# A change to a kernel

A Trainium2 kernel in raw Bass for eight cores. Each change is traced through the code before it is run; then its result is given, and at the end why.

## The inputs

From the reference program:

~~~python
kernel_name = 'mk_prb_d2_jaxref_r8_466ff4'
~~~

The reference program's inputs, by name, type and shape, before any split over the cores:

~~~text
L0_attn_u: float32 [2, 1024, 256]
L0_attn_W_in: float32 [256, 1288]
L0_attn_conv_w: float32 [768, 4]
L0_attn_conv_b: float32 [768]
L0_attn_dt_bias: float32 [8]
L0_attn_A_log: float32 [8]
L0_attn_D_param: float32 [8]
L0_attn_norm_w: float32 [512]
L0_attn_W_out: float32 [512, 256]
L0_ffn_w_gate_up: float32 [2048, 256]
L0_ffn_w_proj: float32 [256, 1024]
L1_attn_W_qkv: float32 [768, 256]
L1_attn_b_qkv: float32 [768]
L1_attn_W_out: float32 [256, 256]
L1_attn_b_out: float32 [256]
L1_ffn_weight: float32 [256, 256]
L1_ffn_bias: float32 [256]
L1_ffn_ln_gamma: float32 [256]
L1_ffn_ln_beta: float32 [256]
~~~

## The kernel

This version passes the check below. Parts that the changes do not touch are left out, as marked.

~~~python
from contextlib import ExitStack
import concourse.bass as bass
from concourse import mybir
F32 = mybir.dt.float32
BF16 = mybir.dt.bfloat16
F16 = mybir.dt.float16
ALU = mybir.AluOpType
ACT = mybir.ActivationFunctionType
AX = mybir.AxisListType
P = 128
B, L, D = 2, 1024, 256
NCORES = 8
KD = D // P
SPAN = 512
SPANS = L // SPAN
TT = SPAN // P
NT = L // P
DI, DS, NH, HD, TAPS = 512, 128, 8, 64, 4
CONV = DI + 2 * DS
NXC, NZ = CONV // P, DI // P
FH = 1024
NJ = FH // P
GROUP = 64
# ... lines 24 to 99 left out
QK_COLS = [2 * QS, SPAN, SPAN]
HSUM, YSUM = 2 * P, 2 * P + TT
FILLERS = [
# ... lines 103 to 109 stand in the diff
     ([("second", 0, 2), ("proj", 1, 1), ("proj", 1, 2)], [("proj", 1, 3)] + [("mix", 1, i) for i in range(TT)])],
]
FILLER_WORK = [
    [([], [("turn", 1, 0)]),
     ([("dt", 1, 0)], [("conv", 1, 0)]),
     ([("conv", 1, 1)], []),
     ([], [("proj", 0, 0)])],
    [([], []),
     ([], [("turnq", 0, 0)]),
# ... lines 119 to 125 stand in the diff
    + [("turnq", 1, 0), ("look", 0, 2), ("look", 0, 3), ("q", 1, 0)]
    + [("look", 0, 4), ("second", 1, 0), ("look", 0, 5), ("k", 1, 1)]
    + [("look", 0, 6), ("look", 0, 7), ("second", 1, 1), ("k", 1, 2)]
# ... lines 129 to 133 left out
def build(nc, u, W_in, conv_w, conv_b, dt_bias, A_log, D_param, norm_w, W_out0, w_gate_up, w_proj,
          W_qkv, b_qk, b_v, W_out1, b_out1, w_ffn, b_ffn, gamma, beta, own, unseen1, unseen2, out):
    with ExitStack() as ctx:
        def sb(name, shape, dt=F32):
            return ctx.enter_context(nc.sbuf_tensor(name, shape, dt))
        def sem(name):
            return ctx.enter_context(nc.semaphore(name))
# ... lines 141 to 143 left out
        wo0 = sb("wo0", [P, NZ, D])
        wqkvT = sb("wqkvT", [P, KD, 3 * D])
        xd_mem = sb("xd_mem", [P, NZ * SPAN])
# ... lines 147 to 158 left out
        mhalf = sb("mhalf", [P, NT])
        all_ones = sb("all_ones", [P, P])
        cw = sb("cw", [P, NXC, TAPS])
        cb = sb("cb", [P, NXC])
        nw = sb("nw", [P, NZ])
        dpar = sb("dpar", [P, NZ])
# ... lines 165 to 171 left out
        x = sb("x", [P, NT, D])
        xn = sb("xn", [P, TT, D])
# ... lines 174 to 181 left out
        raw = [arena_a[:, m * NXC * (SPAN + 3):(m + 1) * NXC * (SPAN + 3)].rearrange(
            "p (i t) -> p i t", i=NXC) for m in range(2)]
        cv = arena_a[:, 2 * NXC * (SPAN + 3):].rearrange("p (i t) -> p i t", i=NXC)
        prob = [xs_mem[:, SPAN * n:SPAN * (n + 1)] for n in range(NPROB)]
        decay = [arena_b[:, 1024 * k:1024 * (k + 1)].rearrange("p (h l) -> p h l", h=NH) for k in range(2)]
        edec = [arena_b[:, 1024 * (2 + k):1024 * (3 + k)].rearrange("p (h l) -> p h l", h=NH) for k in range(2)]
        bca = [arena_b[:, 1024 * (4 + k):1024 * (5 + k)].rearrange("p (h l) -> p h l", h=NH) for k in range(2)]
        yf = arena_b[:, 6144:8192].rearrange("p (i t) -> p i t", i=NZ)
# ... lines 190 to 195 left out
        vext = arena_c[:, :].rearrange("p (t h c) -> p t h c", t=NT, h=AH)
        xs = xs_mem[:, :].rearrange("p (i t) -> p i t", i=NXC)
# ... lines 198 to 201 left out
        zs = zs_mem[:, :].rearrange("p (i t) -> p i t", i=NZ)
        xd = xd_mem[:, :].rearrange("p (i t) -> p i t", i=NZ)
# ... lines 204 to 212 left out
        btok, gm = arena_d[:, 0:128], arena_d[:, 128:256]
        xw, sdec = arena_d[:, 768:1280], arena_d[:, 1280:1792]
        state = arena_d[:, 1792:2816].rearrange("p (m e) -> p m e", m=2)
        yv = arena_d[:, 2816:3328].rearrange("p (i t) -> p i t", i=NZ)
        ysq = arena_d[:, 3328:3840].rearrange("p (i t) -> p i t", i=NZ)
# ... lines 218 to 227 left out
        dtv = h32[:, :, 0:P]
        dtok = sb("dtok", [P, TT, 2 * NH])
        stats = sb("stats", [P, NT, 6])
# ... lines 231 to 236 stand in the diff
        mm = ctx.enter_context(nc.psum_tensor("mm", [P, 4, 512], F32))
        bank_t = ctx.enter_context(nc.psum_tensor("bank_t", [P, 512], F32))
        bank_g = ctx.enter_context(nc.psum_tensor("bank_g", [P, 512], F32))
        bank_y = ctx.enter_context(nc.psum_tensor("bank_y", [P, 512], F32))
        bank_s = ctx.enter_context(nc.psum_tensor("bank_s", [P, 512], F32))
        acum_d = nc.dram_tensor("acum_d", [NT, NH * P], F32).ap()
# ... lines 243 to 246 left out
def setup_weights(nc, g):
    sem = g.sem
# ... lines 249 to 255 left out
    scale = [half_words(m) for m in (g.arena_b[:, 6144:7168], g.arena_b[:, 7168:8192], g.arena_a[:, 5138:6162])]
    quantised_to = [g.wguT[:, 0, :], g.wguT[:, 1, :], g.wpT[:, :, :].rearrange("p j d -> p (j d)")]
    sum_banks = [g.bank_t, g.bank_y, g.bank_s, g.bank_g]
# ... lines 259 to 280 left out
    def load(sp, x_loaded):
# ... lines 282 to 286 left out
        sp.dma_start(g.win[:, :, 0:2 * DI + 2 * DS + NH], g.W_in.rearrange("(k p) n -> p k n", p=P)).then_inc(ld_win, 16)
# ... lines 288 to 312 left out
    def constants(pool):
# ... lines 314 to 316 left out
        pool.memset(g.win[:, :, 2 * DI + 2 * DS + NH:], 0.0).then_inc(cleared, 1)
# ... lines 318 to 338 left out
    def to_bf16(act, p):
        act.wait_ge(ld_gu[p], 16)
        nc.scalar.copy(wb[p], stage[p]).then_inc(wb_ready[p], 1)
# ... lines 342 to 344 left out
    def first_root(pool):
        pool.wait_ge(first_var, 1)
        nc.gpsimd.tensor_tensor(g.rstd[:, 0:TT], g.veps[:, 0:TT], g.mhalf[:, 0:TT], ALU.pow).then_inc(first_rstd, 1)
    def signed_scale(dve, p):
        dve.wait_ge(guarded, p + 1)
        dve.wait_ge(sign_ready, p + 1)
        nc.vector.tensor_tensor(signed[p], signed[p], scale[p], ALU.mult).then_inc(sized, 1)
# ... lines 352 to 355 left out
    def sizes(act, p):
        act.wait_ge(ld_gu[p], 16)
        nc.scalar.activation(size[p], stage[p], ACT.Abs, scale=2.0).then_inc(size_ready, 1)
    def signs(act, p):
        nc.scalar.activation(signed[p], stage[p], ACT.Sign).then_inc(sign_ready, 1)
    def means(act, p):
        for n in range(4 * p, 4 * (p + 1)):
            act.wait_ge(sums_ready, n + 1)
            nc.scalar.activation(scale[p][:, 512 * (n % 4):512 * (n % 4 + 1)], sum_banks[n % 4][:, :], ACT.Copy,
                                 scale=0.5 / GROUP).then_inc(scale_ready, 1)
    def scaled_outputs(act):
        for i in range(NZ):
            nc.scalar.activation(g.wo0[:, i, :], g.wo0[:, i, :], ACT.Copy, scale=g.nw[:, i:i + 1]).then_inc(wo0_scaled, 1)
# ... lines 369 to 388 left out
    def banks_read(pe):
        pe.wait_ge(f_ready, 2)
        pe.wait_ge(bo_ready, 1)
        pe.wait_ge(wo0_scaled, NZ)
    def keep(dve, p):
        dve.wait_ge(scale_ready, 4 * (p + 1))
        nc.vector.tensor_scalar(scale[p], scale[p], 1e-8, None, ALU.max).then_inc(guarded, 1)
        dve.wait_ge(guarded, p + 1)
        nc.vector.tensor_tensor(size[p], size[p], scale[p], ALU.is_gt).then_inc(kept, 1)
    def straight_through(engine, ops, p):
        engine.wait_ge(kept, p + 1)
        engine.wait_ge(sized, p + 1)
        ops.tensor_tensor(signed[p], size[p], signed[p], ALU.mult).then_inc(joined, 1)
# ... lines 402 to 415 left out
    def rates(dve):
        dve.wait_ge(aexp_ready, 1)
        nc.vector.tensor_scalar(g.nega[:, :], aexp, -1.0, None, ALU.mult).then_inc(nega_ready, 1)
# ... lines 419 to 422 left out
    def ffn_weights(dve):
        dve.wait_ge(fsum_full, 1)
        nc.vector.tensor_scalar(fhalf, g.bank_s[:, 0:1], 0.5 / (D * D), 0.5e-5, ALU.mult, ALU.add).then_inc(f_ready, 1)
        nc.vector.tensor_scalar(fneg, g.bank_s[:, 0:1], -0.5 / (D * D), -0.5e-5, ALU.mult, ALU.add).then_inc(f_ready, 1)
# ... lines 427 to 436 left out
def layer_norm_stats(nc, dve, g, src, norm_no, s, ln_stat, ln_var):
    for i in range(TT):
        nc.vector.bn_stats(g.stats[:, TT * s + i, :], src[:, i, :]).then_inc(ln_stat, 1)
    for i in range(TT):
        dve.wait_ge(ln_stat, 2 * TT * norm_no + i + 1)
        nc.vector.bn_aggr(g.mv[:, TT * s + i, :], g.stats[:, TT * s + i, :]).then_inc(ln_stat, 1)
    dve.wait_ge(ln_stat, 2 * TT * (norm_no + 1))
    cols = slice(TT * s, TT * (s + 1))
    nc.vector.tensor_scalar(g.veps[:, cols], g.mv[:, cols, 1], 1e-5, None, ALU.add).then_inc(ln_var, 1)
def layer_norm_apply(nc, dve, g, src, norm_no, s, ln_rstd, xn_ready):
    dve.wait_ge(ln_rstd, norm_no + 1)
    for i in range(TT):
        t = TT * s + i
        nc.vector.tensor_scalar(g.xn[:, i, :], src[:, i, :], g.mv[:, t, 0:1], g.rstd[:, t:t + 1],
                                ALU.subtract, ALU.mult).then_inc(xn_ready, 1)
def one_sequence(nc, m):
    g = type("Mem", (), m)
    sem = g.sem
    x_loaded, x_out = [sem("x_loaded0"), sem("x_loaded1")], sem("x_out")
    setup = setup_weights(nc, g)
    ln_stat, ln_var, ln_rstd, xn_ready = sem("ln_stat"), sem("ln_var"), sem("ln_rstd"), sem("xn_ready")
# ... lines 458 to 464 left out
    conv_first, conv_tap, xs_ready, halo_ready = (
        sem("conv_first"), sem("conv_tap"), sem("xs_ready"), sem("halo_ready"))
    decay_rel, decay_ready, edec_ready, wend_diff, wend_exp = (
# ... lines 468 to 475 stand in the diff
    hsq_ready, hacc_ready = sem("hsq_ready"), sem("hacc_ready")
    ysq_ready, ysq2_ready, yacc_ready = sem("ysq_ready"), sem("ysq2_ready"), sem("yacc_ready")
# ... lines 478 to 493 left out
    order = [("turn", 0, k) for k in range(KD)] + [("dt", 0, 0)] + [("conv", 0, i) for i in range(NXC)]
    for span in range(SPANS):
        order += [("z", span, i) for i in range(NZ)]
# ... lines 497 to 502 left out
    ring = ["dve" if kind in ("up", "proj", "mix", "q", "k", "look") else "act" for kind, _, _ in order]
# ... lines 504 to 510 left out
    def filled(engine, tile):
        engine.wait_ge(mm_full, place[tile] + 1)
# ... lines 513 to 516 left out
        before = [n for n in range(place[tile]) if slot_of(n) == slot_of(place[tile])]
# ... lines 518 to 527 left out
        use = turns.index((what, n))
# ... lines 529 to 533 left out
    bank_t, bank_g, bank_y, bank_s, mm = g.bank_t, g.bank_g, g.bank_y, g.bank_s, g.mm
# ... lines 535 to 537 left out
    with nc.Block() as block:
        @block.sync
        def _(sp):
            setup.load(sp, x_loaded)
            for s in range(SPANS):
                sp.wait_ge(acum_ready, s + 1)
                for cc in range(TT):
                    sp.dma_start(g.acum_d[TT * s + cc, :].rearrange("(h t) -> h t", h=NH),
                                 g.dtv[VW * cc:VW * cc + NH, 1, :]).then_inc(acum_stored[cc], 16)
# ... lines 547 to 586 left out
            for s in range(SPANS):
                if s:
                    sp.wait_ge(yv_ready, NZ * NT)
# ... lines 590 to 592 left out
                if s == 0:
                    sp.wait_ge(xs_ready, NXC * SPANS)
# ... lines 595 to 611 left out
        def _(pool):
# ... lines 613 to 631 left out
            def norm_root(norm_no, s):
                inverse_root(norm_no + 1, slice(TT * s, TT * s + TT), g.veps, g.rstd, ln_var, ln_rstd)
            setup.constants(pool)
            setup.first_root(pool)
            norm_root(0, 1)
            setup.value_bias(pool)
            setup.small_products(pool)
# ... lines 639 to 644 stand in the diff
                for cc in range(TT):
                    c = TT * s + cc
                    if cc:
# ... lines 648 to 650 left out
                    if s:
                        heads = slice(HG * cc, HG * (cc + 1))
                        pool.wait_ge(xs_ready, NXC * SPANS)
# ... lines 654 to 663 left out
            filled(pool, ("proj", SPANS - 1, TT - 1))
# ... lines 665 to 671 left out
            def last_root(part):
                tiles = LAST_TILES[part]
                inverse_root(3 + part, slice(TT + tiles.start, TT + tiles.stop), g.veps, g.rstd, ln_var, ln_rstd)
# ... lines 675 to 688 left out
            pool.wait_ge(y_full, NT)
            for f in range(TT):
                if f == 0:
                    pool.wait_ge(ln_rstd, 2 + len(LAST_TILES))
# ... lines 693 to 699 left out
        def _(act):
            def decay_exponents(c, heads):
                cc, s = c % TT, c // TT
                act.wait_ge(bca_loaded[c % 2], 16 * (c // 2 + 1))
                act.wait_ge(dtok_ready, s + 1)
                if c >= 2:
                    act.wait_ge(y_full, c - 1)
                for h in heads:
                    nc.scalar.activation(g.decay[c % 2][:, h, :], g.bca[c % 2][:, h, :], ACT.Relu, scale=-1.0,
                                         bias=g.dtok[:, cc, h:h + 1]).then_inc(decay_rel, 1)
            def decay_to_end(c):
                act.wait_ge(wend_diff, c + 1)
                if c:
                    act.wait_ge(xw_ready, c)
# ... lines 714 to 717 left out
            def decay_between(c):
                act.wait_ge(decay_rel, NH * (c + 1))
                nc.scalar.activation(g.decay[c % 2], g.decay[c % 2], ACT.Exp, scale=-1.0).then_inc(decay_ready, 1)
            def decay_from_start(c):
                act.wait_ge(bca_loaded[c % 2], 16 * (c // 2 + 1))
                if c >= 2:
                    act.wait_ge(y_full, c - 1)
                nc.scalar.activation(g.edec[c % 2], g.bca[c % 2], ACT.Exp).then_inc(edec_ready, 1)
            def take_first_high():
                act.wait_ge(xnT_ready, KD)
                for k in range(KD):
                    nc.scalar.copy(g.xhi[:, k, :], bank_of(("turn", 0, k))).then_inc(act_read, 1)
            def take_turned(s, k):
                tile = ("turn", s, k)
# ... lines 732 to 735 left out
                nc.scalar.copy(g.xnT[:, k, :], bank_of(tile)).then_inc(xnT_ready, 1)
                if k == KD - 1:
                    for kk in range(KD):
                        nc.scalar.copy(g.xhi[:, kk, :], bank_of(("turn", s, kk))).then_inc(act_read, 1)
            def take_dt(s):
# ... lines 741 to 745 left out
                nc.scalar.activation(g.dtv[:, 1, :], bank_of(tile)[:, 0:P], ACT.Abs, bias=g.dtb[:, 0:1]).then_inc(dt_act, 1)
                nc.scalar.activation(g.dtv[:, 0, :], bank_of(tile)[:, 0:P], ACT.Relu, bias=g.dtb[:, 0:1]).then_inc(act_read, 1)
                act.wait_ge(dt_act, 3 * s + 1)
                nc.scalar.activation(g.dtv[:, 1, :], g.dtv[:, 1, :], ACT.Exp, scale=-1.0).then_inc(dt_act, 1)
                act.wait_ge(dt_act, 3 * s + 2)
                nc.scalar.activation(g.dtv[:, 1, :], g.dtv[:, 1, :], ACT.Ln, bias=1.0).then_inc(dt_act, 1)
            def take_conv(s, i):
                tile = ("conv", s, i)
                filled(act, tile)
                if s:
                    act.wait_ge(xs_ready, NXC * s)
                nc.scalar.copy(g.raw[s % 2][:, i, 3:3 + SPAN], bank_of(tile)).then_inc(conv_first, 1)
                nc.scalar.activation(g.cv[:, i, :], bank_of(tile), ACT.Identity, bias=g.cb[:, i:i + 1],
                                     scale=g.cw[:, i, 3:4]).then_inc(act_read, 1)
            def take_turned1(s, k):
                tile = ("turn1", s, k)
                filled(act, tile)
                if k == 0:
                    filled(act, ("up", SPANS - 1, NJ - 1))
                    act.wait_ge(xs_ready, NXC * SPANS)
                nc.scalar.copy(xn_of(g, s)[:, k, :], bank_of(tile)).then_inc(act_read, 1)
            def take_own(s, _):
# ... lines 768 to 770 left out
                nc.scalar.copy(g.xqT[:, s, :, :], bank).then_inc(xqT_ready, 1)
                for kk in range(KD):
                    last = nc.scalar.activation(g.xgf[:, s, kk, :], bank[:, kk, :], ACT.Identity, bias=g.bet[:, kk:kk + 1],
                                                scale=g.gam[:, kk:kk + 1])
# ... lines 775 to 779 left out
                nc.scalar.copy(g.xghi[:, s, :, :], g.xgf[:, s, :, :]).then_inc(xghi_ready, 1)
            def take_values(t):
                act.wait_ge(v_const, 2)
                act.wait_ge(v_full, t + 1)
                nc.scalar.copy(g.vext[:, t, :, 0:AD], (bank_g, bank_y)[t % 2][:, 0:D].rearrange(
                    "p (h d) -> p h d", d=AD)).then_inc(v_read, 1)
            def second_part(s, idx):
# ... lines 787 to 789 left out
                nc.scalar.copy(qkp(g, idx, 1)[:, 0:n], g.hsq[:, qn % 2, 0:n]).then_inc(q2_ready, 1)
            def take_qk(s, idx):
                tile, qn, n = ("k" if idx else "q", s, idx), 3 * s + idx, QK_COLS[idx]
                filled(act, tile)
                if s:
                    act.wait_ge(qk_stored[idx], 16 * (3 if idx else 6) * s)
                if idx == 0:
                    for f in range(2):
                        last = nc.scalar.activation(qkp(g, idx, 0)[:, QS * f:QS * (f + 1)], bank_of(tile)[:, QS * f:QS * (f + 1)],
                                                    ACT.Identity, bias=g.bqk[:, f:f + 1])
                else:
                    last = nc.scalar.activation(qkp(g, idx, 0), bank_of(tile), ACT.Identity, bias=g.bqk[:, 1 + idx:2 + idx])
                last.then_inc(q1_ready, 1)
            take = {"turn": take_turned, "dt": lambda s, _: take_dt(s), "conv": take_conv,
# ... lines 804 to 823 left out
            setup.means(act, 2)
            take_conv(0, 4)
            setup.signs(act, 2)
# ... lines 827 to 837 stand in the diff
                        act.wait_ge(yf_ready, TT * s)
# ... lines 839 to 850 stand in the diff
                        act.wait_ge(yv_ready, NZ * TT * s)
                    else:
                        act.wait_ge(setup.bv_full, 1)
                    nc.scalar.activation(g.xd[:, i, :], g.xs[:, i, :], ACT.Copy, scale=g.dpar[:, i:i + 1]).then_inc(xd_ready, 1)
                def high_part(j):
                    hn = NJ * s + j
                    h_made(act, hn)
                    if s and j == 0:
                        filled(act, ("proj", s - 1, TT - 1))
                    nc.scalar.copy(g.hhi[:, j, :], g.h32[:, hn % 3, :]).then_inc(hhi_ready, 1)
# ... lines 861 to 872 left out
                for j in range(NJ):
                    hn = NJ * s + j
                    filled(act, ("gate", s, j))
                    if hn >= 2:
                        h_made(act, hn - 2)
                    nc.scalar.activation(g.hsil[:, hn % 2, :], bank_of(("gate", s, j)), ACT.Silu).then_inc(act_read, 1)
# ... lines 879 to 889 stand in the diff
                    act.wait_ge(yf_ready, c + 1)
                    if c:
                        act.wait_ge(ysq2_ready, c)
                    nc.scalar.activation(g.ysq[:, :, :], g.yf[:, :, P * (c % TT):P * (c % TT + 1)], ACT.Square).then_inc(ysq_ready, 1)
                for cc in range(TT):
                    if s == 0:
                        fill_in(FILLERS[s][cc][0])
                    if cc + 1 < TT:
                        decay_to_end(TT * s + cc + 1)
# ... lines 899 to 904 stand in the diff
                    fill_in(FILLERS[s][cc][1])
                    if s and cc == 0:
                        for i in range(NZ):
# ... lines 908 to 917 left out
            def exponentials(n):
# ... lines 919 to 923 left out
                nc.scalar.activation(g.prob[n % NPROB][:, 0:width], score_banks[n % 3][:, 0:width], ACT.Exp,
                                     scale=1.0 / 4.0).then_inc(exp_done, 1)
            def take_sums(c):
# ... lines 927 to 929 left out
                nc.scalar.copy(g.osb[:, c % 2, :], bank_s[:, QS * (c % TT):QS * (c % TT + 1)]).then_inc(osb_ready, 1)
# ... lines 931 to 938 left out
        def _(dve):
            def layer_norm(norm_no, s, src):
                layer_norm_stats(nc, dve, g, src, norm_no, s, ln_stat, ln_var)
                layer_norm_apply(nc, dve, g, src, norm_no, s, ln_rstd, xn_ready)
            def span_of_x(s):
                return g.x[:, TT * s:TT * (s + 1), :]
            wide_h = [P, NH, HD]
            def low_turned(s):
                for k in range(KD):
                    evacuated(dve, ("turn", s, k))
                    nc.vector.tensor_tensor(g.xlo[:, k, :], g.xnT[:, k, :], g.xhi[:, k, :], ALU.subtract).then_inc(xlo_ready, 1)
            def step_sizes(s):
# ... lines 951 to 954 left out
                nc.vector.tensor_scalar(g.dtv[:, 0, :], g.dtv[:, 2, :], g.nega[:, 0:1], None, ALU.mult).then_inc(dt_ready, 1)
                dve.wait_ge(dt_ready, 2 * s + 2)
                nc.vector.tensor_tensor_scan(g.dtv[:, 1, :], g.all_ones[:, :], g.dtv[:, 0, :], 0.0, ALU.mult, ALU.add).then_inc(acum_ready, 1)
            def convolve(s, i):
                cn = NXC * s + i
                evacuated(dve, ("conv", s, i))
                dve.wait_ge(conv_first, cn + 1)
                if i == 0 and s:
                    nc.vector.tensor_copy(g.raw[1][:, :, 0:3], g.raw[0][:, :, SPAN:SPAN + 3]).then_inc(halo_ready, 1)
                    dve.wait_ge(halo_ready, s)
                for w in range(TAPS - 1):
                    if w:
                        dve.wait_ge(conv_tap, 3 * cn + w)
                    nc.vector.scalar_tensor_tensor(
                        out=g.cv[:, i, :], in0=g.raw[s % 2][:, i, w:w + SPAN], scalar=g.cw[:, i, w:w + 1],
                        in1=g.cv[:, i, :], op0=ALU.mult, op1=ALU.add).then_inc(conv_tap, 1)
            def convolve_pair(first):
# ... lines 972 to 975 left out
                for w in range(TAPS - 1):
                    for m, i in enumerate(pair):
                        if w:
                            dve.wait_ge(conv_tap, 3 * first + 2 * (w - 1) + m + 1)
                        nc.vector.scalar_tensor_tensor(
                            out=g.cv[:, i, :], in0=g.raw[0][:, i, w:w + SPAN], scalar=g.cw[:, i, w:w + 1],
                            in1=g.cv[:, i, :], op0=ALU.mult, op1=ALU.add).then_inc(conv_tap, 1)
# ... lines 983 to 988 left out
            def add_projected(s, i):
                t, tile = TT * s + i, ("proj", s, i)
# ... lines 991 to 993 left out
                nc.vector.scalar_tensor_tensor(out=g.x[:, t, :], in0=bank_of(tile)[:, 0:D], scalar=g.rss[:, TT + i:TT + i + 1],
                                               in1=g.x[:, t, :], op0=ALU.mult, op1=ALU.add).then_inc(dve_read, 1)
            def add_mixed(s, i):
# ... lines 997 to 1000 left out
                nc.vector.scalar_tensor_tensor(out=g.x[:, t, :], in0=bank_of(tile)[:, 0:D], scalar=g.rss[:, i:i + 1],
                                               in1=g.x[:, t, :], op0=ALU.mult, op1=ALU.add).then_inc(dve_read, 1)
            def gate_output(c):
                s, cc = divmod(c, TT)
                dve.wait_ge(y_full, c + 1)
                if c:
                    dve.wait_ge(yf_ready, c)
                dve.wait_ge(xd_ready, NZ * (s + 1))
                nc.vector.tensor_tensor(g.yv[:, :, :], bank_y[:, :].rearrange("p (i t) -> p i t", i=NZ),
                                        g.xd[:, :, P * cc:P * (cc + 1)], ALU.add).then_inc(yv_ready, NZ)
                dve.wait_ge(yv_ready, NZ * (c + 1))
                if s and cc == 0:
                    filled(dve, ("mix", s - 1, TT - 1))
                nc.vector.tensor_tensor(g.yf[:, :, P * cc:P * (cc + 1)], g.yv[:, :, :],
                                        g.zs[:, :, P * cc:P * (cc + 1)], ALU.mult).then_inc(yf_ready, 1)
            def decay_state(c):
                dve.wait_ge(over_chunk, c + 1)
                if c:
                    dve.wait_ge(state_ready, c)
                    nc.vector.tensor_tensor(g.sdec[:, :].rearrange("p (h e) -> p h e", h=NH),
                                            g.state[:, (c - 1) % 2, :].rearrange("p (h e) -> p h e", h=NH),
                                            g.wend[:, 2, :].unsqueeze(2).broadcast_to(wide_h), ALU.mult).then_inc(sdec_ready, 1)
# ... lines 1023 to 1050 left out
            def maximum(part, h):
                tile = ("look", part, h)
                filled(dve, tile)
# ... lines 1054 to 1060 left out
            def split_max(n):
# ... lines 1062 to 1067 left out
                nc.vector.tensor_scalar(m0, top, -1.0, None, ALU.mult).then_inc(m_split, 1)
                dve.wait_ge(m_split, 4 * n + 1)
                nc.vector.scalar_tensor_tensor(out=rest, in0=top, scalar=-1.0, in1=m0, op0=ALU.mult,
# ... lines 1071 to 1078 left out
            def take_max(n):
                rows = MROWS * len(batch(n)[1])
                bank_t_full(dve, "max", n)
# ... lines 1082 to 1091 stand in the diff
                dve.wait_ge(yf_ready, c + 1)
                dve.wait_ge(ysq2_ready, c)
                dve.wait_ge(yacc_ready, c)
                nc.vector.tensor_tensor(g.ysq[:, :, :], yc, yc, ALU.mult).then_inc(ysq_ready, 1)
# ... lines 1096 to 1099 left out
            def mean_square(i):
                tile = ("mix", 1, i)
                filled(dve, tile)
                if i == 0:
                    evacuated(dve, ("mix", 0, TT - 1))
                nc.vector.tensor_scalar(g.vss[:, i:i + 1], bank_of(tile)[:, D:D + 1], 1.0 / DI, 1e-5, ALU.mult,
                                        ALU.add).then_inc(yss_var, 1)
            def late_stats(part):
                tiles, base = LAST_TILES[part], 4 * TT + 2 * LAST_TILES[part].start
                for i in tiles:
                    evacuated(dve, ("mix", 1, i))
                    nc.vector.bn_stats(g.stats[:, TT + i, :], g.x[:, TT + i, :]).then_inc(ln_stat, 1)
                for n, i in enumerate(tiles):
                    dve.wait_ge(ln_stat, base + n + 1)
                    nc.vector.bn_aggr(g.mv[:, TT + i, :], g.stats[:, TT + i, :]).then_inc(ln_stat, 1)
                cols = slice(TT + tiles.start, TT + tiles.stop)
                dve.wait_ge(ln_stat, base + 2 * len(tiles))
                nc.vector.tensor_scalar(g.veps[:, cols], g.mv[:, cols, 1], 1e-5, None, ALU.add).then_inc(ln_var, 1)
            def late_apply(part):
                dve.wait_ge(ln_rstd, 3 + part)
                filled(dve, ("turnq", 0, 0))
                for i in LAST_TILES[part]:
                    t = TT + i
                    nc.vector.tensor_scalar(g.xn[:, i, :], g.x[:, t, :], g.mv[:, t, 0:1], g.rstd[:, t:t + 1],
                                            ALU.subtract, ALU.mult).then_inc(xn_ready, 1)
            work = {"turn": lambda s, _: low_turned(s), "dt": lambda s, _: step_sizes(s), "conv": convolve,
                    "turnq": lambda s, _: low_own(s), "k": split_qk, "q": split_qk,
                    "third": lambda s, i: third_part(3 * s + i), "look": maximum, "split": split_first,
                    "max": lambda _, n: take_max(n), "proj": add_projected}
            def by_token(s):
                dve.wait_ge(dtok_turned, s + 1)
                if s:
                    dve.wait_ge(decay_rel, NH * TT * s)
                turned = bank_g[:, 0:2 * P].rearrange("p (a c r) -> p a c r", a=2, c=TT)
                nc.vector.tensor_copy(g.dtok[:, :, :].rearrange("p c (a h) -> p a c h", a=2),
                                      turned[:, :, :, 0:NH]).then_inc(dtok_ready, 1)
                dve.wait_ge(dtok_ready, s + 1)
                end_decay(TT * s)
            def take_first_turned():
                for k in range(KD):
                    filled(dve, ("turn", 0, k))
                    nc.vector.tensor_copy(g.xnT[:, k, :], bank_of(("turn", 0, k))).then_inc(xnT_ready, 1)
            setup.first_norm_stats(dve, x_loaded)
            dve.wait_ge(x_loaded[1], 16)
            layer_norm_stats(nc, dve, g, span_of_x(1), 0, 1, ln_stat, ln_var)
# ... lines 1145 to 1147 left out
            layer_norm_apply(nc, dve, g, span_of_x(1), 0, 1, ln_rstd, xn_ready)
# ... lines 1149 to 1164 left out
            setup.signed_scale(dve, 2)
            setup.straight_through(dve, nc.vector, 2)
            setup.out_bias(dve)
# ... lines 1168 to 1174 stand in the diff
                    nc.vector.tensor_tensor(g.hlo[:, j, :], g.h32[:, hn % 3, :], g.hhi[:, j, :], ALU.subtract).then_inc(hlo_ready, 1)
                def add_square(j):
                    dve.wait_ge(hsq_ready, (NJ - 1) * s + j)
                    dve.wait_ge(hacc_ready, NJ * s + j)
                    nc.vector.tensor_tensor(g.hacc[:, :], g.hacc[:, :], g.hsq[:, j % 2, :], ALU.add).then_inc(hacc_ready, 1)
                def steps_times_x(c):
                    cc = c % TT
                    dve.wait_ge(x_turned, c + 1)
                    if c >= 2:
                        dve.wait_ge(y_full, c - 1)
                    nc.vector.tensor_tensor(g.xdt[c % 2].rearrange("p (h e) -> p h e", h=NH),
                                            bank_t[:, :].rearrange("p (h e) -> p h e", h=NH),
                                            g.dtok[:, cc, NH:2 * NH].unsqueeze(2).broadcast_to(wide_h), ALU.mult).then_inc(xdt_ready, 1)
                def state_rows(c):
                    dve.wait_ge(wend_exp, c + 1)
                    dve.wait_ge(xdt_ready, c + 1)
                    if c:
                        dve.wait_ge(s_full, c)
                    nc.vector.tensor_tensor(g.xw[:, :].rearrange("p (h e) -> p h e", h=NH),
                                            g.xdt[c % 2].rearrange("p (h e) -> p h e", h=NH),
# ... lines 1195 to 1201 stand in the diff
                    cc = c % TT
                    dve.wait_ge(xs_ready, NXC * (c // TT + 1))
# ... lines 1204 to 1214 stand in the diff
                    evacuated(dve, ("gate", s, j))
                    filled(dve, ("up", s, j))
                    if j == 0:
# ... lines 1218 to 1224 left out
                            dve.wait_ge(hacc_ready, hn - 2)
                        dve.wait_ge(hhi_ready, hn - 2)
                        dve.wait_ge(hlo_ready, hn - 2)
# ... lines 1228 to 1240 stand in the diff
                    if j == NJ - 1:
                        end_decay(TT * s + 1)
                        mask_and_decay(TT * s)
                for cc in range(TT):
# ... lines 1245 to 1256 left out
                    dve.wait_ge(s_full, c + 1)
                    dve.wait_ge(sdec_ready, c + 1)
                    if c >= 2:
                        dve.wait_ge(y_full, c - 1)
                    nc.vector.tensor_tensor(g.state[:, c % 2, :], g.sdec[:, :], bank_s[:, :], ALU.add).then_inc(state_ready, 1)
                    if cc + 1 < TT:
# ... lines 1263 to 1269 stand in the diff
                                                    ALU.mult, ALU.add).then_inc(hss_var, 1)
                        if cc + 2 < TT:
                            end_decay(c + 2)
# ... lines 1273 to 1275 left out
                if s == 0:
                    by_token(1)
                    for kind, span, i in SPAN_END_WORK:
# ... lines 1279 to 1287 stand in the diff
            for i in range(2):
                mean_square(i)
            for i in range(2):
# ... lines 1291 to 1308 left out
            def normalise(c):
                T, gr = divmod(c, GROUPS)
                bank_t_full(dve, "spread", c)
                nc.vector.tensor_tensor(g.onT[:, gr, QS * T:QS * (T + 1)], g.osb[:, c % 2, :], bank_t[:, P:P + QS],
                                        ALU.mult).then_inc(bt_read, 1)
# ... lines 1314 to 1339 left out
        def _(pe):
            def turn(out, src):
                rows = src.shape[0]
                return nc.tensor.transpose(out, src, g.identf[0:rows, 0:rows])
            def turn_tokens(tile, norm_no):
                k = tile[2]
                ring_free(pe, tile)
                for i in range(TT):
                    if norm_no is None:
                        pe.wait_ge(setup.first_xn, i + 1)
                    else:
                        pe.wait_ge(xn_ready, TT * norm_no + i + 1)
# ... lines 1352 to 1378 left out
                tile, cols = ("proj", s, i), slice(P * i, P * (i + 1))
# ... lines 1380 to 1402 left out
            def turn_own(s, _):
                tile = ("turnq", s, 0)
                ring_free(pe, tile)
                for i in range(TT):
                    for k in range(KD):
                        at = QS * k + QB * i
                        last = nc.tensor.matmul(bank_of(tile)[:, at:at + QB], g.xn[:, i, P * k:P * (k + 1)], g.sel[:, :],
                                                start=True, stop=True)
                last.then_inc(mm_full, 1)
            def mix(s, i):
                tile = ("mix", s, i)
                ring_free(pe, tile)
                pe.wait_ge(yf_ready, TT * s + (i + 1 if s else TT))
                for i2 in range(NZ):
                    last = nc.tensor.matmul(bank_of(tile)[:, 0:D], g.yf[:, i2, P * i:P * (i + 1)], g.wo0[:, i2, :],
                                            start=(i2 == 0), stop=(i2 == NZ - 1))
# ... lines 1419 to 1428 left out
                nc.tensor.matmul(bank_of(tile), g.qst[T][0:KROWS, h, :], g.kst[s][0:KROWS, h, :],
                                 start=True, stop=True).then_inc(mm_full, 1)
# ... lines 1431 to 1437 stand in the diff
                for k in range(KD):
                    last = nc.tensor.matmul((bank_g, bank_y)[t % 2][:, 0:D],
# ... lines 1440 to 1448 left out
            fill = {"turn": lambda s, k: turn_tokens(("turn", s, k), 0),
                    "turn1": lambda s, k: turn_tokens(("turn1", s, k), 1 + s),
                    "dt": project_steps,
                    "conv": lambda s, i: project(("conv", s, i), DI + P * i, P),
                    "turnq": turn_own, "k": project_qk, "q": project_qk, "look": scores_for_max,
                    "proj": project_hidden, "mix": mix,
                    "v": lambda _, t: value_tile(t), "max": lambda _, n: turn_max(n)}
            def sum_partitions(acc, at, done):
                for i in range(TT):
                    last = nc.tensor.matmul(bank_g[:, at + i:at + i + 1], acc[:, P * i:P * (i + 1)],
# ... lines 1459 to 1461 left out
            for k in range(KD):
                turn_tokens(("turn", 0, k), None)
            setup.group_sums(pe, 0)
            pe.wait_ge(setup.ld_win, 16)
            project_steps(0, 0)
# ... lines 1467 to 1473 stand in the diff
                    last = turn(bank_g[:, P * a:P * (a + 1)], g.dtv[:, row, :])
                last.then_inc(dtok_turned, 1)
            def turn_chunk(c):
                s, cc = divmod(c, TT)
                cols = slice(P * cc, P * (cc + 1))
                pe.wait_ge(xs_ready, NXC * (s + 1))
                if c:
                    pe.wait_ge(xdt_ready, c)
                for i in range(NZ):
                    last = turn(bank_t[:, P * i:P * (i + 1)], g.xs[:, i, cols])
# ... lines 1484 to 1490 stand in the diff
                    pe.wait_ge(hacc_ready, NJ * (s + 1))
                    sum_partitions(g.hacc, HSUM, hss_full)
                if cc == 3:
                    pe.wait_ge(hss_var, s + 1)
                turn(bank_g[:, 0:P], g.xs[:, NZ, cols])
                nc.tensor.matmul(bank_g[:, P:2 * P], g.xs[:, NZ, cols], g.xs[:, NZ + 1, cols],
                                 start=True, stop=True).then_inc(bg_ready, 1)
            for i in range(NXC):
# ... lines 1499 to 1502 left out
                project(("conv", 0, i), DI + P * i, P)
                if i == 4:
                    turn_steps(0)
            for s in range(SPANS):
                for i in range(NZ):
# ... lines 1508 to 1510 left out
                pe.wait_ge(xlo_ready, KD * (s + 1))
                if s == 0:
# ... lines 1513 to 1521 stand in the diff
                    c, cols = TT * s + cc, slice(P * cc, P * (cc + 1))
                    for kind, span, i in FILLERS[s][cc][0]:
# ... lines 1524 to 1530 stand in the diff
                    if cc + 1 < TT:
                        turn_chunk(c + 1)
# ... lines 1533 to 1536 left out
                    pe.wait_ge(m_ready, c + 1)
                    if c:
                        pe.wait_ge(cdec_ready, c)
                        pe.wait_ge(yv_ready, NZ * c)
                    for h in range(NH):
# ... lines 1542 to 1548 left out
                    last.then_inc(y_full, 1)
# ... lines 1550 to 1576 left out
            def scores_less_max(n):
# ... lines 1578 to 1581 left out
                if n == 0:
                    pe.wait_ge(v_read, NT)
# ... lines 1584 to 1726 left out
~~~

## The check

Each version is built for the chip and then run in the instruction-level simulator with its race detector on. The run must end, and the outputs must be finite and agree with the reference within bounds. A version can fail by a data race, a semaphore race, a deadlock, NaN or inf, wrong values, a read of memory that it has not written, or a refusal by the build. The simulator fills memory that was never written with NaN and refuses most reads of bytes that still belong to an earlier tile.

## Change 1, to the kernel above

~~~diff
--- before.py
+++ after.py
@@ -103,7 +103,7 @@
     [([("turn", 1, 0), ("turn", 1, 1)], [("dt", 1, 0), ("conv", 1, 0)]),
      ([("conv", 1, 1), ("conv", 1, 2)], [("conv", 1, 3)]),
      ([("conv", 1, 4), ("conv", 1, 5)], [("proj", 0, 0)]),
-     ([("proj", 0, 1), ("proj", 0, 2)], [("proj", 0, 3)])],
+     ([("proj", 0, 1), ("proj", 0, 2), ("proj", 0, 3)], [])],
     [([], [("turn1", 0, 0), ("turn1", 0, 1), ("turnq", 0, 0)]),
      ([], [("q", 0, 0), ("k", 0, 1)]),
      ([("second", 0, 0), ("k", 0, 2)], [("second", 0, 1), ("proj", 1, 0)]),
@@ -119,7 +119,7 @@
      ([("q", 0, 0), ("k", 0, 1)], [("third", 0, 0), ("k", 0, 2)]),
      ([("third", 0, 1), ("third", 0, 2), ("proj", 1, 0)], [("proj", 1, 1), ("proj", 1, 2)])],
 ]
-SPAN_END_WORK = [("proj", 0, 1), ("proj", 0, 2), ("proj", 0, 3), ("conv", 1, 2), ("conv", 1, 3)]
+SPAN_END_WORK = [("proj", 0, 1), ("proj", 0, 2), ("proj", 0, 3), ("conv", 1, 2)]
 LAST_TILES = [range(0, 2), range(2, 3), range(3, TT)]
 AFTER_NORM = (
     [("look", 0, 0), ("look", 0, 1)] + [("turn1", 1, k) for k in range(KD)]
@@ -231,6 +231,7 @@
         mv = sb("mv", [P, NT, 2])
         veps = sb("veps", [P, NT])
         rstd = sb("rstd", [P, NT])
+        shift = sb("shift", [P, TT])
         vss = sb("vss", [P, 2 * TT])
         rss = sb("rss", [P, 2 * TT])
         wend = sb("wend", [P, 3, NH])
@@ -468,8 +469,9 @@
         sem("decay_rel"), sem("decay_ready"), sem("edec_ready"), sem("wend_diff"), sem("wend_exp"))
     cdec_ready, over_chunk = sem("cdec_ready"), sem("over_chunk")
     x_turned, bg_ready, s_full, y_full = sem("x_turned"), sem("bg_ready"), sem("s_full"), sem("y_full")
-    xdt_ready, bg_read, xw_ready, m_ready = (
-        sem("xdt_ready"), sem("bg_read"), sem("xw_ready"), sem("m_ready"))
+    xdt_ready, bg_read, btok_ready, xw_ready, m_ready = (
+        sem("xdt_ready"), sem("bg_read"), sem("btok_ready"), sem("xw_ready"), sem("m_ready"))
+    ln_shift = sem("ln_shift")
     xd_ready, wo1_loaded = sem("xd_ready"), sem("wo1_loaded")
     sdec_ready, state_ready, yv_ready, yf_ready = sem("sdec_ready"), sem("state_ready"), sem("yv_ready"), sem("yf_ready")
     hhi_ready, hlo_ready = sem("hhi_ready"), sem("hlo_ready")
@@ -639,6 +641,10 @@
             for s in range(SPANS):
                 if s:
                     norm_root(1, 0)
+                    pool.wait_ge(ln_rstd, 2)
+                    nc.gpsimd.tensor_scalar(g.shift[:, :], g.mv[:, 0:TT, 0], -1.0, None, ALU.mult).then_inc(ln_shift, 1)
+                    pool.wait_ge(ln_shift, 1)
+                    nc.gpsimd.tensor_tensor(g.shift[:, :], g.shift[:, :], g.rstd[:, 0:TT], ALU.mult).then_inc(ln_shift, 1)
                 for j in range(NJ):
                     if j and j % 2 == 0:
                         add_even_square(s, j)
@@ -827,11 +833,32 @@
             take_conv(0, 5)
             setup.to_bf16(act, 2)
             setup.small_loaded(act)
+            def take_xs(s, i):
+                act.wait_ge(conv_tap, 3 * (NXC * s + i + 1) + (2 if s == 0 and i % 2 == 0 else 0))
+                if s:
+                    act.wait_ge(yf_ready, TT * s)
+                    act.wait_ge(y_full, TT * s)
+                nc.scalar.activation(g.xs[:, i, :], g.cv[:, i, :], ACT.Silu).then_inc(xs_ready, 1)
+            def keys_of_state(c):
+                act.wait_ge(bg_ready, c + 1)
+                if c:
+                    act.wait_ge(s_full, c)
+                nc.scalar.copy(g.btok[:, :], bank_g[:, 0:P]).then_inc(btok_ready, 1)
+            def normalise_first():
+                filled(act, ("turn", 1, KD - 1))
+                act.wait_ge(ln_shift, 2)
+                for i in range(TT):
+                    nc.scalar.activation(g.xn[:, i, :], g.x[:, i, :], ACT.Identity, bias=g.shift[:, i:i + 1],
+                                         scale=g.rstd[:, i:i + 1]).then_inc(xn_ready, 1)
             for s in range(SPANS):
                 decay_exponents(TT * s, range(NH))
                 decay_to_end(TT * s)
                 decay_from_start(TT * s)
                 decay_between(TT * s)
+                if s:
+                    decay_exponents(TT * s + 1, range(NH))
+                    for i in range(NZ):
+                        take_xs(s, i)
                 for i in range(NZ):
                     filled(act, ("z", s, i))
                     if s:
@@ -839,12 +866,6 @@
                     nc.scalar.activation(g.zs[:, i, :], bank_of(("z", s, i)), ACT.Silu).then_inc(act_read, 1)
                 if s == 0:
                     setup.scaled_outputs(act)
-                def take_xs(i):
-                    act.wait_ge(conv_tap, 3 * (NXC * s + i + 1) + (2 if s == 0 and i % 2 == 0 else 0))
-                    if s:
-                        act.wait_ge(yf_ready, TT * s)
-                        act.wait_ge(y_full, TT * s)
-                    nc.scalar.activation(g.xs[:, i, :], g.cv[:, i, :], ACT.Silu).then_inc(xs_ready, 1)
                 def skip_part(i):
                     act.wait_ge(xs_ready, NXC * s + i + 1)
                     if s:
@@ -879,11 +900,16 @@
                     if j:
                         high_part(j - 1)
                         square(j - 1)
-                    for i in range(2 * j, min(2 * j + 2, NXC)):
-                        take_xs(i)
+                    for i in (range(2 * j, min(2 * j + 2, NXC)) if s == 0 else range(NZ, NXC) if j == 0 else []):
+                        take_xs(s, i)
                     if s == 0 and j >= NZ:
                         skip_part(j - NZ)
-                    decay_exponents(TT * s + 1, [j])
+                    if s == 0:
+                        decay_exponents(TT * s + 1, [j])
+                    if s and j == 2:
+                        normalise_first()
+                    if j == NJ - 2 - s:
+                        keys_of_state(TT * s)
                 high_part(NJ - 1)
                 square(NJ - 1)
                 def output_squares(c):
@@ -899,6 +925,7 @@
                         decay_from_start(TT * s + cc + 1)
                         if cc:
                             decay_exponents(TT * s + cc + 1, range(NH))
+                        keys_of_state(TT * s + cc + 1)
                         decay_between(TT * s + cc + 1)
                     if s:
                         fill_in(FILLERS[s][cc][0])
@@ -1082,10 +1109,9 @@
                 if n >= 2:
                     dve.wait_ge(m_loaded[n - 2], 16)
                 nc.vector.tensor_copy(g.nm[0:rows, n % 2, :], bank_t[:, :].bitcast(BF16)[0:rows, 0:P]).then_inc(bt_read, 1)
-            def layer_norm1():
+            def layer_norm1_stats():
                 evacuated(dve, ("mix", 0, TT - 1))
-                filled(dve, ("turn", 1, KD - 1))
-                layer_norm(1, 0, span_of_x(0))
+                layer_norm_stats(nc, dve, g, span_of_x(0), 1, 0, ln_stat, ln_var)
             def last_squares():
                 c = NT - 1
                 yc = g.yf[:, :, P * (TT - 1):]
@@ -1168,7 +1194,7 @@
             setup.ffn_weights(dve)
             for s in range(SPANS):
                 if s:
-                    layer_norm1()
+                    layer_norm1_stats()
                 def low_part(j):
                     hn = NJ * s + j
                     dve.wait_ge(hhi_ready, hn + 1)
@@ -1195,7 +1221,7 @@
                                             g.wend[:, 1, :].unsqueeze(2).broadcast_to(wide_h), ALU.mult).then_inc(xw_ready, 1)
                 def mask_and_decay(c):
                     dve.wait_ge(decay_ready, c + 1)
-                    dve.wait_ge(bg_read, 2 * (c + 1))
+                    dve.wait_ge(bg_read, c + 1)
                     nc.vector.tensor_tensor(g.decay[c % 2], g.decay[c % 2],
                                             g.gm[:, :].unsqueeze(1).broadcast_to([P, NH, P]), ALU.mult).then_inc(m_ready, 1)
                 def decay_rows(c):
@@ -1204,11 +1230,10 @@
                     dve.wait_ge(edec_ready, c + 1)
                     cT = g.xs[:, NXC - 1, P * cc:P * (cc + 1)].unsqueeze(1).broadcast_to([P, NH, P])
                     nc.vector.tensor_tensor(g.edec[c % 2], g.edec[c % 2], cT, ALU.mult).then_inc(cdec_ready, 1)
-                def keys_of_state(c):
+                def masked_keys(c):
                     dve.wait_ge(bg_ready, c + 1)
                     if c:
                         dve.wait_ge(m_ready, c)
-                    nc.vector.tensor_copy(g.btok[:, :], bank_g[:, 0:P]).then_inc(bg_read, 1)
                     nc.vector.tensor_tensor(g.gm[:, :], bank_g[:, P:2 * P], g.upper[:, :], ALU.mult).then_inc(bg_read, 1)
                 for j in range(NJ):
                     hn = NJ * s + j
@@ -1228,13 +1253,13 @@
                     nc.vector.tensor_tensor(g.h32[:, hn % 3, :], g.hsil[:, hn % 2, :], bank_of(("up", s, j)), ALU.mult).then_inc(dve_read, 1)
                     if j:
                         low_part(j - 1)
-                    if j == NJ - 4:
+                    if j == NJ - 4 - s:
                         steps_times_x(TT * s)
-                    if j == NJ - 3:
+                    if j == NJ - 3 - s:
                         state_rows(TT * s)
-                    if j == NJ - 2:
-                        keys_of_state(TT * s)
-                    if s and j == 4:
+                    if j == NJ - 2 - s:
+                        masked_keys(TT * s)
+                    if s and j == NJ - 2:
                         decay_rows(TT)
                     if j and j % 2 == 0:
                         add_square(j - 1)
@@ -1263,7 +1288,7 @@
                         decay_state(c + 1)
                         steps_times_x(c + 1)
                         state_rows(c + 1)
-                        keys_of_state(c + 1)
+                        masked_keys(c + 1)
                         if cc + 1 == 2:
                             dve.wait_ge(hss_full, s + 1)
                             nc.vector.tensor_scalar(g.vss[:, TT:2 * TT], bank_g[:, HSUM:HSUM + TT], 1.0 / FH, 1.1920929e-07,
@@ -1279,9 +1304,10 @@
                         work[kind](span, i)
                     dve.wait_ge(yss_full, 1)
                     nc.vector.tensor_scalar(g.vss[:, 0:TT], bank_g[:, YSUM:YSUM + TT], 1.0 / DI, 1e-5, ALU.mult, ALU.add).then_inc(yss_var, 1)
-                    convolve(1, 4)
+                    convolve(1, 3)
                     for i in range(TT):
                         add_mixed(0, i)
+                    convolve(1, 4)
                     convolve(1, 5)
             last_squares()
             add_projected(1, TT - 1)
@@ -1431,7 +1457,8 @@
             def value_tile(t):
                 if t == 0:
                     pe.wait_ge(hss_var, SPANS)
-                    pe.wait_ge(bg_read, 2 * NT)
+                    pe.wait_ge(bg_read, NT)
+                    pe.wait_ge(btok_ready, NT)
                     pe.wait_ge(yv_ready, NZ * NT)
                 if t >= 2:
                     pe.wait_ge(v_read, t - 1)
@@ -1467,7 +1494,8 @@
             def turn_steps(s):
                 pe.wait_ge(acum_ready, s + 1)
                 if s:
-                    pe.wait_ge(bg_read, 2 * TT * s)
+                    pe.wait_ge(bg_read, TT * s)
+                    pe.wait_ge(btok_ready, TT * s)
                 else:
                     pe.wait_ge(setup.scale_ready, 4 * setup.pieces)
                 for a, row in enumerate((1, 2)):
@@ -1484,7 +1512,8 @@
                 last.then_inc(x_turned, 1)
                 pe.wait_ge(dtok_ready, s + 1)
                 if c:
-                    pe.wait_ge(bg_read, 2 * c)
+                    pe.wait_ge(bg_read, c)
+                    pe.wait_ge(btok_ready, c)
                 if c == TT:
                     pe.wait_ge(yss_var, 1)
                 if cc == 2:
@@ -1513,9 +1542,9 @@
                     for k in range(KD):
                         pe.wait_ge(setup.quantised[k], 1)
                 for j in range(NJ):
-                    if j == NJ // 2:
-                        if s == 0:
-                            setup.banks_read(pe)
+                    if s == 0 and j == NJ // 2:
+                        setup.banks_read(pe)
+                    if j == (2 if s else NJ // 2):
                         turn_chunk(TT * s)
                     swiglu(s, j)
                 for cc in range(TT):
@@ -1524,7 +1553,7 @@
                         if kind in fill:
                             fill[kind](span, i)
                     pe.wait_ge(xw_ready, c + 1)
-                    pe.wait_ge(bg_read, 2 * c + 1)
+                    pe.wait_ge(btok_ready, c + 1)
                     if c:
                         pe.wait_ge(state_ready, c)
                     nc.tensor.matmul(bank_s[:, :], g.btok[:, :], g.xw[:, :], start=True, stop=True).then_inc(s_full, 1)
~~~

### Trace

1. The diff, in order.
- FILLERS[0][3]: ("proj",0,3) moves before chunk 3's state matmul.
- SPAN_END_WORK drops conv(1,3), which now runs after `yss_var`. conv(1,4) moves behind `add_mixed`.
- New SBUF `shift` [P,4]; new semaphores `btok_ready`, `ln_shift`.
- Pool computes -mean*rstd into `shift`.
- ACT gains `keys_of_state` (bank_g[:,0:P] to btok) and `normalise_first` (x to xn). In span 1, xs tiles 0..3 and the chunk 5 exponents come earlier.
- DVE keeps only the statistics of norm 1. `masked_keys` reads bank_g[:,P:2P]; `bg_read` now counts 1 per chunk.
- In span 1, chunk 4's turn moves to j=2, with steps at 3, rows at 4, keys at 5 and decay_rows at 6.
- PE waits use `bg_read` c plus `btok_ready` c.

2. Filler move. Can proj(0,3) block before `s_full` 4? The sequence is conv(1,5), proj(0,0), proj(0,1), proj(0,2), proj(0,3). With four slots, proj(0,3) would follow conv(1,5), which ACT empties from FILLERS[0][2][0]. The slot function is left out, but tile order is unchanged. No cycle appears in the printed lines.

3. Convolutions. DVE order is still (1,0), (1,1), (1,2), (1,3), (1,4), (1,5). Span 0 gives 18 taps, so `take_xs(1,0)` waits 21, (1,3) waits 30 and (1,5) waits 36. ACT now waits for 30 before reading z. DVE issues conv(1,3) before `add_mixed`, so it does not need the z tiles. Tiles 4 and 5 are taken at j=0, after conv(1,5) can finish. Overwriting xs keeps `yf_ready` 4 and `y_full` 4.

4. Early chunk 5 exponents. `decay_exponents(5)` waits bca_loaded[1] at 48, dtok_ready 2 and y_full 4. decay[1] was last read for chunk 3, and y_full 4 closes that. `decay_between(4)` waited decay_rel 40 before these additions. The load of bca is in left-out SP lines.

5. The shift. Pool `norm_root(1, 0)` waits on `ln_var`, which follows the mv writes, and raises ln_rstd to 2. The first pool operation waits 2, the second waits ln_shift 1, and ACT waits 2. Every byte of `shift` is written before use. [P,1] scale and bias are legal on ACT, and both pool operands are in SBUF.

6. xn. Its previous readers are the turns of span 1; `filled(act, ("turn", 1, KD - 1))` covers them. x[0:4] was finished by DVE before the statistics, ordered through ln_var and Pool. xn_ready goes 4 to 8, and turn1 waits 5 to 8. The late DVE additions wait `filled(dve, ("turnq", 0, 0))`, whose matmuls follow turn1, so increments of the two engines stay apart.

7. Deadlock in span 1. PE runs swiglu 0 and 1, then turn_chunk(4) waits xs_ready 12, xdt_ready 4, bg_read 4, btok_ready 4 and yss_var 1. ACT produces xs 12 at j=0, after only gate 0. DVE at j=3 needs x_turned 5, and ACT at j=5 needs bg_ready 5. Both come from j=2. DVE decay_rows at j=6 has edec_ready 5 from ACT's head of the span. Closed.

8. Deadlock between chunks. ACT at cc=2 of span 1 waits bg_ready 8 in keys_of_state(7) before its own pre-fill. PE must first issue k(0,2). With four slots its slot was last used by turn1(0,1), which ACT emptied at cc=0. The projection's inputs come from turn1 also. DVE's wend_exp for chunk 7 comes from `decay_to_end`, ahead of the keys. No cycle.

9. btok life. Chunk c's copy waits s_full c, after the matmul that read chunk c-1. The matmul waits btok_ready c+1. At c=0, ACT at j=6 has passed h_made(4), which follows DVE's setup work. The gm write waits m_ready c, and mask_and_decay waits bg_read c+1. For c=7, the bank_g reuse waits bg_read 8 and btok_ready 8. Counts agree.

10. bank_g itself. Before the change, DVE did both reads:
`nc.vector.tensor_copy(g.btok[:, :], bank_g[:, 0:P])` and the gm product, in one queue. Now ACT issues `nc.scalar.copy(g.btok[:, :], bank_g[:, 0:P])` and DVE issues the product on `bank_g[:, P:2 * P]`. bank_g is [P,512] F32, 2 KiB, exactly one bank, and both reads span all 128 partitions. Is one ordered against the other?

11. For chunk 0, ACT waits only bg_ready 1; DVE waits only bg_ready 1. For chunk 1, ACT waits bg_ready 2 and s_full 1; DVE waits bg_ready 2 and m_ready 1. For chunk 4, ACT waits bg_ready 5 and s_full 4; DVE waits bg_ready 5 and m_ready 4. For chunk 7, it is bg_ready 8 on both, with s_full 7 and m_ready 7. DVE never waits on btok_ready, and ACT never waits on bg_read. PE's waits on both come only before the next write. One increment of bg_ready can therefore release both reads together.

12. The Trainium skill's PSUM page states that two engines on one bank and quadrant collide, ScalarE read with VectorE read included, even at disjoint columns, and that readers then get wrong data. Disjoint columns do not close this. At cc+1=2 the DVE read of HSUM in the same bank is likewise unordered with ACT's copy.

13. Does a printed read elsewhere depend on such sharing? `take_first_high` waits xnT_ready KD before ACT reads the turned banks that DVE read, so that pair is ordered. No printed line shows two readers left free in one bank before this change. Whether the detector counts a pair of reads is not shown.

14. Weighing. Waits, counts, the shift and the xn handover close. The one unclosed place is the ACT/DVE pair in bank_g, present for all eight chunks, first at chunk 0. The forecast is a PSUM bank conflict reported as a data race. The doubt is whether the detector treats two reads as one; if it does not, the version should pass.

Verdict before the run: it fails with a data race (chance of passing: 46 in 100).

### Result

The version failed with a data race.

~~~text
PsumBankConflict: PSUM bank conflict (core 0): DVE READ(bank_g) and the earlier Activation READ(bank_g) both use PSUM bank 5, partitions 0-31, and nothing orders them: the earlier instruction is Activation instruction #94 and engine DVE is only synchronized with Activation instructions through #90.
Prior Instruction I-560 : ACT TensorCopy wait:S[bg_ready]>=1 out=[dt.float32@arena_d_set:[[4096, 128], [1, 128]]] in=[dt.float32@bank_g_set:[[512, 128], [1, 128]]]  update:S[btok_ready]++1
Current Instruction I-1353 : DVE TensorTensor wait:S[bg_ready]>=1 out=[dt.float32@arena_d_set+128:[[4096, 128], [1, 128]]] in=[dt.float32@bank_g_set+128:[[512, 128], [1, 128]], dt.float32@upper_set:[[128, 128], [1, 128]]] op=AluOpType.mult  update:S[bg_read]++1
~~~

## Trying a fix

Steps 10 and 11 found it at chunk 0: Activation's `btok` copy (I-560) and DVE's `gm` product (I-1353) both wait only `bg_ready` 1 and read `bank_g`, bank 5. The product needs `btok_ready` c + 1, which also orders the later HSUM read.

~~~diff
--- before.py
+++ after.py
@@ -1233,4 +1233,5 @@
                 def masked_keys(c):
                     dve.wait_ge(bg_ready, c + 1)
+                    dve.wait_ge(btok_ready, c + 1)
                     if c:
                         dve.wait_ge(m_ready, c)
~~~

Each DVE product, and the HSUM read behind it, now follows Activation's copy of the same chunk; the next copy already follows `bg_read` through PE. The new risk is a cycle. The copies at j = 6 and j = 5 need only h tiles and squares that DVE has already served, and between chunks the copy precedes `decay_between`, so none appears. A fault hidden behind the first report, likely in the moved span 1 work, remains the main doubt. Chance of passing: 82 in 100.

The patched version passed the check.

The pass confirms that one added wait orders the pair and brings no deadlock in the simulator; the patched version was not run on a chip. It cures the fault and keeps the copy on ACT, giving up any overlap of the two reads. The forecast's "need only h tiles and squares" is false: the copies also need `bg_ready` from PE, and the one at j = 5 stands behind `normalise_first`, which waits `ln_shift` 2 from Pool.

## Why change 1 failed

The Trainium skill's PSUM page gives the rule that decides the case: two engines may not use one bank and quadrant at once, even when both only read and the columns are disjoint. The check holds pairs of reads to it too. Before the change both reads sat in DVE's one in-order queue. A run on a chip could go wrong: the page reports `PSUM_COLLISION` and wrong data for overlapping ScalarE and VectorE reads. Whether these two overlap on a chip was not run.

The trace in hindsight. The cause was reached; steps 10 to 12 decided it and hold. The result settles the doubt in step 13, whether the detector counts a pair of reads: it does. Step 12 also named the `HSUM` read; in the patched version it follows ACT's copy of chunk 2 (chunk 6 in span 1), because it stands behind that chunk's `masked_keys` in DVE's queue. Steps 2 and 8 rest on a slot function that is left out ("With four slots"). The patched version keeps ACT's `keys_of_state` and ends, which agrees with their finding of no deadlock.

To carry over. When one of two reads of a PSUM bank moves to another engine, look for waits that order one reader after the other, directly or through a third engine, wherever they share a quadrant of the bank. Disjoint columns and a shared producer semaphore do not keep them apart.
